# A change to a kernel

A Trainium2 kernel in raw Bass. Each change is traced through the code before it is run; then its result is given, and at the end why.

## The inputs

From the reference program:

~~~python
kernel_name = 'mk_flamingo_gated_d4_seqx_r4_9761d4'
~~~

The reference program's inputs, by name, type and shape:

~~~text
x: float32 [4, 512, 256]
ctx_1024: float32 [4, 512, 256]
mask_SxS2_bk1: bool [512, 512]
mask_Bx1xSxS2_ik1: int32 [4, 1, 512, 512]
g_xattn: float32 [4]
g_ffn: float32 [4]
L0_xattn_Wq: float32 [256, 256]
L0_xattn_bq: float32 [256]
L0_xattn_Wk: float32 [256, 256]
L0_xattn_bk: float32 [256]
L0_xattn_Wv: float32 [256, 256]
L0_xattn_bv: float32 [256]
L0_xattn_Wo: float32 [256, 256]
L0_xattn_bo: float32 [256]
L0_ffn_router_w: float32 [16, 256]
L0_ffn_router_b: float32 [16]
L0_ffn_expert_w: float32 [16, 256, 256]
L1_xattn_Wv: float32 [16, 16]
L1_xattn_Wk: float32 [16, 16]
L1_xattn_Wq: float32 [16, 16]
L1_xattn_Wo: float32 [256, 256]
L1_xattn_bo: float32 [256]
L1_ffn_ln1_weight: float32 [256]
L1_ffn_ln1_bias: float32 [256]
L1_ffn_ln2_weight: float32 [256]
L1_ffn_ln2_bias: float32 [256]
L1_ffn_qkv_weight: float32 [384, 256]
L1_ffn_proj_weight: float32 [256, 256]
L1_ffn_router_weight: float32 [256, 8]
L1_ffn_moe_w1: float32 [8, 256, 512]
L1_ffn_moe_w2: float32 [8, 512, 256]
L2_xattn_w1_w: float32 [256, 256]
L2_xattn_w1_b: float32 [256]
L2_xattn_w2_w: float32 [256, 512]
L2_xattn_w2_b: float32 [256]
L2_ffn_router_w: float32 [8, 256]
L2_ffn_router_b: float32 [8]
L2_ffn_w1: float32 [8, 2048, 256]
L2_ffn_b1: float32 [8, 2048]
L2_ffn_w2: float32 [8, 256, 1024]
L2_ffn_b2: float32 [8, 256]
L3_xattn_Wq: float32 [256, 256]
L3_xattn_bq: float32 [256]
L3_xattn_Wk: float32 [256, 256]
L3_xattn_bk: float32 [256]
L3_xattn_Wv: float32 [256, 256]
L3_xattn_bv: float32 [256]
L3_xattn_Wo: float32 [256, 256]
L3_xattn_bo: float32 [256]
L3_ffn_q_node_w: float32 [15, 256]
L3_ffn_q_node_b: float32 [15]
L3_ffn_q_w1: float32 [16, 256, 64]
L3_ffn_q_b1: float32 [16, 64]
L3_ffn_q_w2: float32 [16, 64, 256]
L3_ffn_q_b2: float32 [16, 256]
L3_ffn_k_node_w: float32 [15, 256]
L3_ffn_k_node_b: float32 [15]
L3_ffn_k_w1: float32 [16, 256, 64]
L3_ffn_k_b1: float32 [16, 64]
L3_ffn_k_w2: float32 [16, 64, 256]
L3_ffn_k_b2: float32 [16, 256]
L3_ffn_v_node_w: float32 [15, 256]
L3_ffn_v_node_b: float32 [15]
L3_ffn_v_w1: float32 [16, 256, 64]
L3_ffn_v_b1: float32 [16, 64]
L3_ffn_v_w2: float32 [16, 64, 256]
L3_ffn_v_b2: float32 [16, 256]
~~~

## The kernel

This version passes the check below. Parts that the changes do not touch are left out, as marked.

~~~python
from contextlib import ExitStack
import concourse.bass as bass
# ... lines 3 to 8 stand in the diff
P = 128
B, S, D = 4, 512, 256
TILES = B * S // P
TPB = S // P
DC = D // P
H, HD = 16, 16
GH = 4
# ... lines 16 to 18 left out
MASKED = -(2.0 ** 100)
Q_PART = (0, 0, 1, 1, 0, 2)
K_PART = (0, 1, 0, 1, 2, 0)
# ... lines 22 to 27 stand in the diff
        self.nc, self.name, self.ctx, self.sems = nc, name, ExitStack(), []
    def __enter__(self):
        return self
# ... lines 31 to 35 left out
    def sb(self, name, shape, dt=F32):
        return self.ctx.enter_context(self.nc.sbuf_tensor(f"{self.name}_{name}", shape, dt))
    def ps(self, name, shape, dt=F32):
        return self.ctx.enter_context(self.nc.psum_tensor(f"{self.name}_{name}", shape, dt))
    def sem(self, name):
        s = self.nc.alloc_semaphore(f"{self.name}_{name}")
        self.sems.append(s)
        return s
class Held:
    pass
def at(i, n=1):
    return slice(i, i + n) if isinstance(i, int) else bass.ds(i, n)
def load_stage(nc, k, a):
    with Stage(nc, "load") as st:
        loaded, tanh_done, cast_done = st.sem("loaded"), st.sem("tanh_done"), st.sem("cast_done")
# ... lines 51 to 53 left out
            def _(sp):
                sp.dma_start(k.X[:], a["x"].rearrange("(t p) d -> p t d", p=P)).then_inc(loaded, DMA)
                sp.dma_start(graw[:], a["gates"]).then_inc(loaded, DMA)
                sp.dma_start(k.ident[:], a["ident"]).then_inc(loaded, DMA)
                sp.wait_ge(loaded, 3 * DMA)
            @block.scalar
            def _(act):
                act.wait_ge(loaded, 3 * DMA)
                act.activation(k.tg[:], graw[:], ACT.Tanh).then_inc(tanh_done, 1)
                act.wait_ge(tanh_done, 1)
            @block.vector
            def _(dve):
                dve.wait_ge(loaded, 3 * DMA)
                dve.tensor_copy(k.ident_bf[:], k.ident[:]).then_inc(cast_done, 1)
                dve.wait_ge(cast_done, 1)
def layernorm_stage(nc, k, name, src, dst, dst_T, affine=None):
    with Stage(nc, name) as st:
# ... lines 71 to 77 left out
        tp = st.ps("tp", [P, 4, 512])
        stat_step, aggr_done, std_done = st.sem("stat_step"), st.sem("aggr_done"), st.sem("std_done")
        scale_step, norm_done, tp_full = st.sem("scale_step"), st.sem("norm_done"), st.sem("tp_full")
# ... lines 81 to 85 left out
                def _(sp):
                    for j in range(2):
                        sp.dma_start(wb[:, j, :], affine[j]).then_inc(wb_loaded, DMA)
# ... lines 89 to 140 left out
        parts = st.sb("parts", [P, 4, 3, S], BF16)
# ... lines 142 to 149 left out
        w_loaded, ctx_loaded, v_full, v_evac = (st.sem(n) for n in ("w_loaded", "ctx_loaded", "v_full", "v_evac"))
# ... lines 151 to 259 left out
def attention_core(nc, k, name, vp, atn, qk_dram, scale, selsum, bo, gate, mask=None, tril2=None):
    AV0, EXP0, S0, M0, AVS0, ONE = 3, 2, 2, 1, 2, 1
    with Stage(nc, name) as st:
        rows = mask[0].shape[1] // TPB if mask else 1
# ... lines 264 to 272 left out
        sel = st.sb("sel", [P, GH])
# ... lines 274 to 282 left out
        ps_st = st.ps("st", [P, 4, S])
# ... lines 284 to 291 left out
        loaded = [st.sem(f"stack_loaded{u}") for u in range(2)]
# ... lines 293 to 308 left out
        with nc.Block() as block:
# ... lines 310 to 342 left out
            def _(pe):
# ... lines 344 to 416 left out
                def body(it, first, last):
                    G = 2 * it
# ... lines 419 to 488 left out
                def evacuate(G, u):
                    act.wait_ge(av_done, 2 * G + 2 + AV0)
                    act.wait_ge(atn_done, G - 1 + AVS0)
                    act.copy(avs[u][:], ps_av[:]).then_inc(av_evac, 1)
# ... lines 493 to 574 left out
def attention_out(nc, k, name, atn, wo, gate):
    with Stage(nc, name) as st:
        w = st.sb("w", [P, GROUPS, D])
        po = st.ps("po", [P, 8, 512])
        w_loaded, out_full, out_evac = st.sem("w_loaded"), st.sem("out_full"), st.sem("out_evac")
        with nc.Block() as block:
            @block.sync
            def _(sp):
                sp.dma_start(w[:], wo).then_inc(w_loaded, DMA)
# ... lines 584 to 594 left out
            def _(dve):
                for t in range(TILES):
                    dve.wait_ge(out_full, t + 1)
                    dve.scalar_tensor_tensor(out=k.X[:, t, :], in0=po[:, t % 8, 0:D], scalar=k.tg[:, gate:gate + 1],
                                             in1=k.X[:, t, :], op0=ALU.mult, op1=ALU.add).then_inc(out_evac, 1)
# ... lines 600 to 610 left out
class Chain:
    def __init__(self, eng, sem, base=0):
        self.eng, self.sem, self.base, self.n = eng, sem, base, 0
# ... lines 614 to 617 left out
def over(x, n):
    return x.unsqueeze(2).broadcast_to([x.shape[0], x.shape[1], n])
def transpose_stage(nc, k, name, src, dst_T):
    with Stage(nc, name) as st:
        tp = st.ps("tp", [P, 4, 512])
        tp_full, act_evac, dve_evac = st.sem("tp_full"), st.sem("act_evac"), st.sem("dve_evac")
        def bank(n):
            return dst_T[:, n % DC, (n // DC) * S:(n // DC + 1) * S], tp[:, n % 4, :]
        with nc.Block() as block:
            @block.tensor
            def _(pe):
                for n in range(DC * B):
# ... lines 630 to 634 left out
                    mm.then_inc(tp_full, 1)
            @block.scalar
            def _(act):
                for n in range(0, DC * B, 2):
                    act.wait_ge(tp_full, n + 1)
                    act.copy(*bank(n)).then_inc(act_evac, 1)
            @block.vector
            def _(dve):
# ... lines 643 to 649 stand in the diff
        rbb = st.sb("rbb", [P, E])
        ranks = st.sb("ranks", [P, E])
        lg, pr, work, sel, one, tmp = (st.sb(n, [P, TILES, E]) for n in ("lg", "pr", "work", "sel", "one", "tmp"))
# ... lines 653 to 673 stand in the diff
                for t in range(TILES):
# ... lines 675 to 684 stand in the diff
                act.activation(pr[:], lg[:], ACT.Exp).then_inc(exp_done, 1)
            @block.vector
            def _(dve):
                do = Chain(dve, step)
                def row_sum(out, x):
                    do(dve.tensor_reduce(out, x, AX.X, ALU.add))
                dve.wait_ge(loaded, n_loads * DMA)
# ... lines 692 to 694 left out
                dve.tensor_tensor(lg[:], lg[:], over(m[:], E), ALU.subtract).then_inc(shifted, 1)
                dve.wait_ge(exp_done, 1)
                if kind == "probs":
                    row_sum(s[:], pr[:])
                    do(dve.reciprocal(r[:], s[:]))
# ... lines 700 to 735 stand in the diff
    with Stage(nc, name) as st:
# ... lines 737 to 743 stand in the diff
                    sp.dma_start(w[:, c], expert_w[:, c * P:(c + 1) * P, :].rearrange("e p n -> p e n")).then_inc(w_loaded, DMA)
            @block.tensor
            def _(pe):
                pe.wait_ge(w_loaded, DC * DMA)
                with pe.Fori(0, E // 2) as pair:
                    for t in range(TILES):
                        pe.wait_ge(evac, TILES * pair + t + 1)
# ... lines 751 to 755 left out
            def _(dve):
                dve.sem_inc(evac, BANKS)
                with dve.Fori(0, E // 2) as pair:
                    for t in range(TILES):
                        dve.wait_ge(full, TILES * pair + t + 1)
                        dve.scalar_tensor_tensor(out=k.X[:, t, :], in0=po[:, t % BANKS, 0:D], scalar=gates[:, t, bass.ds(2 * pair, 1)],
                                                 in1=k.X[:, t, :], op0=ALU.mult, op1=ALU.add).then_inc(x_step, 1)
# ... lines 763 to 857 stand in the diff
        gT = st.sb("gT", [E, TILES, P])
        tp = st.ps("tp", [E, TILES, P])
        po = st.ps("po", [P, 4, 512])
        loaded, t_full, t_evac, o_full, o_evac = (st.sem(n) for n in ("loaded", "t_full", "t_evac", "o_full", "o_evac"))
        with nc.Block() as block:
            @block.sync
            def _(sp):
                sp.dma_start(b2s[:], b2).then_inc(loaded, DMA)
            @block.tensor
            def _(pe):
# ... lines 868 to 872 left out
                for t in range(TILES):
                    if t >= 4:
                        pe.wait_ge(o_evac, t - 3)
                    pe.matmul(po[:, t % 4, 0:D], gT[:, t, :], b2s[:], start=True, stop=True).then_inc(o_full, 1)
            @block.vector
            def _(dve):
                dve.wait_ge(t_full, 1)
                dve.tensor_copy(gT[:], tp[:]).then_inc(t_evac, 1)
                for t in range(TILES):
                    dve.wait_ge(o_full, t + 1)
                    dve.tensor_tensor(k.X[:, t, :], po[:, t % 4, 0:D], k.X[:, t, :], ALU.add).then_inc(o_evac, 1)
def expert_layer_0(nc, k, a):
    layernorm_stage(nc, k, "l0f_ln", k.X, k.XN, k.XNT)
    with ExitStack() as ctx:
        gates = ctx.enter_context(nc.sbuf_tensor("l0f_gates", [P, TILES, 16], F32))
        router_stage(nc, k, "l0f_r", a, k.XNT, a["r0w"], a["r0b"], 16, 6, "probs", 4, gates)
        linear_experts_stage(nc, k, "l0f_e", a["e0w"], gates, 16)
# ... lines 890 to 899 stand in the diff
        po = st.ps("po", [P, 4, 512])
        loaded, full, evac = st.sem("loaded"), st.sem("full"), st.sem("evac")
        with nc.Block() as block:
            @block.sync
            def _(sp):
                sp.dma_start(w[:], w_dram.rearrange("(c p) n -> p c n", p=P)).then_inc(loaded, DMA)
# ... lines 906 to 915 left out
            def _(act):
                for t in range(TILES):
                    act.wait_ge(full, t + 1)
                    act.copy(qkv[:, t, :], po[:, t % 4, 0:width]).then_inc(evac, 1)
def short_attention_stage(nc, k, name, qkv, ao):
    KV, QH = 4, 4
# ... lines 922 to 924 left out
    with Stage(nc, name) as st:
        prod = st.sb("prod", [P, 2, KV, QH, HD])
        sc = st.sb("sc", [P, TPB, B, B, H])
        m, s, r = (st.sb(n, [P, TPB * B, H]) for n in ("m", "s", "r"))
        step, prod_full, prod_used, shifted, exp_done, p_ready, ao_step = (
            st.sem(n) for n in ("step", "prod_full", "prod_used", "shifted", "exp_done", "p_ready", "ao_step"))
# ... lines 931 to 936 left out
        with nc.Block() as block:
# ... lines 938 to 957 left out
            def _(act):
                act.wait_ge(shifted, 1)
                act.activation(sc3, sc3, ACT.Exp, scale=HD ** -0.5).then_inc(exp_done, 1)
            @block.vector
            def _(dve):
# ... lines 963 to 975 left out
                dve.tensor_tensor(sc3, sc3, over_keys(m[:]), ALU.subtract).then_inc(shifted, 1)
# ... lines 977 to 979 left out
                dve.tensor_tensor(sc3, sc3, over_keys(r[:]), ALU.mult).then_inc(p_ready, 1)
                with dve.Fori(0, TPB) as a:
                    for n, (sq, t) in enumerate(PAIRS_CAUSAL):
                        dve.wait_ge(prod_full, NP_ * a + NP_ * TPB + n + 1)
                        out = ao5[:, sq, bass.ds(a, 1)].rearrange("p a g h d -> p (a g h d)")
                        src = prod[:, n % 2].rearrange("p g h d -> p (g h d)")
                        if t == 0:
                            dve.tensor_scalar(out, src, 1.0, None, ALU.mult).then_inc(prod_used, 1)
                        else:
# ... lines 989 to 996 stand in the diff
        layernorm_stage(nc, k, "l1f_ln1", k.XN, y, k.XNT, affine=(a["ln1w"], a["ln1b"]))
        with ExitStack() as inner:
            qkv = inner.enter_context(nc.sbuf_tensor("l1f_qkv", [P, TILES, 384], F32))
            qkv_stage(nc, k, "l1f_qkv_s", a["qkvw"], qkv, 384)
            short_attention_stage(nc, k, "l1f_sa", qkv, y[:])
        transpose_stage(nc, k, "l1f_t", y, k.XNT)
# ... lines 1003 to 1011 stand in the diff
        po = st.ps("po", [P, 4, 512])
        loaded, full, evac = st.sem("loaded"), st.sem("full"), st.sem("evac")
        with nc.Block() as block:
            @block.sync
            def _(sp):
                sp.dma_start(w[:], w_dram.rearrange("(c p) n -> p c n", p=P)).then_inc(loaded, DMA)
# ... lines 1018 to 1027 left out
            def _(dve):
                for t in range(TILES):
                    dve.wait_ge(full, t + 1)
                    dve.tensor_tensor(acc[:, t, :], po[:, t % 4, 0:D], acc[:, t, :], ALU.add).then_inc(evac, 1)
def add_scaled_stage(nc, k, name, src, gate):
    with Stage(nc, name) as st:
        done = st.sem("done")
        with nc.Block() as block:
            @block.vector
            def _(dve):
                dve.scalar_tensor_tensor(out=k.X[:].rearrange("p t d -> p (t d)"), in0=src.rearrange("p t d -> p (t d)"),
                                         scalar=k.tg[:, gate:gate + 1], in1=k.X[:].rearrange("p t d -> p (t d)"),
                                         op0=ALU.mult, op1=ALU.add).then_inc(done, 1)
                dve.wait_ge(done, 1)
# ... lines 1042 to 1053 left out
        (qb_ready, s_full, negm_done, nbias_done, exp_done, t_full, t_evac, o_full, o_evac, r_step, tick) = (
            st.sem(n) for n in ("qb_ready", "s_full", "negm_done", "nbias_done", "exp_done", "t_full", "t_evac",
                                "o_full", "o_evac", "r_step", "tick"))
# ... lines 1057 to 1139 left out
        bias = st.sb("bias", [P, DC])
        po = st.ps("po", [P, 4, 512])
        loaded, full, evac = st.sem("loaded"), st.sem("full"), st.sem("evac")
        with nc.Block() as block:
            @block.sync
            def _(sp):
                sp.dma_start(w[:], w_dram.rearrange("(c p) n -> p c n", p=P)).then_inc(loaded, DMA)
                sp.dma_start(bias[:], bias_dram).then_inc(loaded, DMA)
# ... lines 1148 to 1167 left out
        bias = st.sb("bias", [P, D])
        po = st.ps("po", [P, 4, 512])
        loaded, full, evac, step = st.sem("loaded"), st.sem("full"), st.sem("evac"), st.sem("step")
        with nc.Block() as block:
            @block.sync
            def _(sp):
                sp.dma_start(w[:], w_dram.rearrange("(c p) n -> p c n", p=P)).then_inc(loaded, DMA)
                sp.dma_start(bias[:], bias_dram).then_inc(loaded, DMA)
# ... lines 1176 to 1198 left out
        def sb(name):
            return ctx.enter_context(nc.sbuf_tensor("l2x_" + name, [P, DC, B * S], F32))
        qT, ctxT, v = sb("qT"), sb("ctxT"), ctx.enter_context(nc.sbuf_tensor("l2x_v", [P, TILES, D], F32))
        with Stage(nc, "l2x_ld") as st:
            loaded = st.sem("loaded")
            with nc.Block() as block:
                @block.sync
                def _(sp):
                    sp.dma_start(ctxT[:], a["ctxT"].rearrange("(c p) n -> p c n", p=P)).then_inc(loaded, DMA)
                    sp.dma_start(v[:], a["ctx"].rearrange("(t p) d -> p t d", p=P)).then_inc(loaded, DMA)
                    sp.wait_ge(loaded, 2 * DMA)
# ... lines 1210 to 1213 left out
def tree_stage(nc, k, name, a, node_w, node_b, sel_T, sel_Tb):
    NODES, LEAVES = 15, 16
# ... lines 1216 to 1220 left out
        ps = st.ps("ps_n", [P, TILES, NODES])
        tp = st.ps("tp", [LEAVES, TILES, P])
        loaded, full, step, sel_done, t_full = (st.sem(n) for n in ("loaded", "full", "step", "sel_done", "t_full"))
        with nc.Block() as block:
            @block.sync
            def _(sp):
                sp.dma_start(w[:], node_w.rearrange("(c p) e -> p c e", p=P)).then_inc(loaded, DMA)
                sp.dma_start(nb[:], node_b).then_inc(loaded, DMA)
# ... lines 1229 to 1257 left out
def leaves_stage(nc, k, name, a, w1, b1, w2, b2, sel_T, sel_Tb, dst, feature_major):
    FC = 8
    LEAVES = 16
    with Stage(nc, name) as st:
        w1s = st.sb("w1", [P, DC, FC * P])
        w2s = st.sb("w2", [P, FC, D])
        b1s = st.sb("b1", [P, FC])
# ... lines 1265 to 1269 left out
        ht = st.sb("ht", [P, FC, S])
        ph = st.ps("ph", [P, 2, S])
        pm = st.ps("pm", [P, 2, S])
        po = st.ps("po", [P, 4, 512])
        loaded, spread_done, selb_ready, h_full, relu_done, h_ready, o_full, o_evac, tick = (
            st.sem(n) for n in ("loaded", "spread_done", "selb_ready", "h_full", "relu_done", "h_ready", "o_full", "o_evac", "tick"))
# ... lines 1276 to 1287 left out
            def _(pool):
                with pool.Fori(0, B) as b:
                    pool.wait_ge(o_full, NO * b)
                    pool.sem_inc(tick, 1)
                    pool.tensor_copy(selb[:], sel_T[:, bass.ds(b * S, S)]).then_inc(selb_ready, 1)
# ... lines 1293 to 1342 left out
def scale_values_stage(nc, k, name, v, gate):
    with Stage(nc, name) as st:
        done = st.sem("done")
        with nc.Block() as block:
            @block.vector
            def _(dve):
                dve.tensor_scalar(v, v, k.tg[:, gate:gate + 1], None, ALU.mult).then_inc(done, 1)
                dve.wait_ge(done, 1)
def tree_layer(nc, k, a):
    layernorm_stage(nc, k, "l3f_ln", k.X, k.XN, k.XNT)
    with ExitStack() as ctx:
        def sb(name, shape, dt=F32):
            return ctx.enter_context(nc.sbuf_tensor("l3f_" + name, shape, dt))
# ... lines 1356 to 1373 left out
                                a["b3o"], HD ** -0.5, 3, tril2=a["tril2"]),
        lambda: tree_layer(nc, k, a),
    ]
# ... lines 1377 to 1392 stand in the diff
        p = f"L3_ffn_{x}_"
        a |= {f"t{x}nw": T(n[p + "node_w"]), f"t{x}nb": all_rows(n[p + "node_b"]), f"t{x}w1": n[p + "w1"],
              f"t{x}b1": columns(n[p + "b1"].reshape(-1)), f"t{x}w2": n[p + "w2"], f"t{x}b2": n[p + "b2"]}
    a["spread"] = np.kron(np.eye(16, dtype=f32), np.ones((1, 64), f32))
    return a
_OUT = (B, S, D)
def build(nc, a, out, stop=99):
    k = Held()
    with ExitStack() as ctx:
        k.X = ctx.enter_context(nc.sbuf_tensor("X", [P, TILES, D], F32))
        norm = ctx.enter_context(nc.sbuf_tensor("norm", [P, 2 * TILES * D], F32))
        k.XN = norm[:, 0:TILES * D].rearrange("p (t d) -> p t d", t=TILES)
        k.XNT = norm[:, TILES * D:].rearrange("p (c n) -> p c n", c=DC)
        k.ATN = norm[:].rearrange("p (g n) -> p g n", g=B * GROUPS)
        k.tg = ctx.enter_context(nc.sbuf_tensor("tg", [P, 8], F32))
# ... lines 1408 to 1413 stand in the diff
                                    a["b0o"], HD ** -0.5, 0, mask=(a["m0"], a["m0T"], False)),
        ] + more_stages(nc, k, a)
        for n, stage in enumerate(stages):
# ... lines 1417 to 1419 left out
def store_stage(nc, k, out):
    with Stage(nc, "store") as st:
        stored = st.sem("stored")
        with nc.Block() as block:
            @block.sync
            def _(sp):
                sp.dma_start(out.rearrange("b (t p) d -> p (b t) d", p=P), k.X[:]).then_inc(stored, DMA)
                sp.wait_ge(stored, DMA)
def lay_out(v):
# ... lines 1429 to 1431 left out
    def all_rows(x):
        return np.ascontiguousarray(np.broadcast_to(x.reshape(1, -1), (P, x.size)))
# ... lines 1434 to 1444 left out
    def T(x):
        return np.ascontiguousarray(np.swapaxes(x, -1, -2))
# ... lines 1447 to 1449 left out
    zero = np.zeros(D, f32)
# ... lines 1451 to 1470 left out
          "zero_rows": all_rows(zero), "w1o": strips(T(n[p + "Wo"])), "b1o": all_rows(n[p + "bo"])}
# ... lines 1472 to 1483 left out
~~~

## The check

Each version is built for the chip and then run in the instruction-level simulator with its race detector on. The run must end, and the outputs must be finite and agree with the reference within bounds. A version can fail by a data race, a semaphore race, a deadlock, NaN or inf, wrong values, a read of memory that it has not written, or a refusal by the build. The simulator fills memory that was never written with NaN and refuses most reads of bytes that still belong to an earlier tile. The race detector takes semaphore waits and drains, with what follows from them, as order. Queue order serves between TensorE's matmuls and transposes, except in the row-tile case below; on another engine it does not order a compute instruction's write after an earlier compute instruction's read, whatever the distance. It also counts as data races, when nothing orders them, two engines on one PSUM bank and 32-partition quadrant, reads included; two matmuls from different row tiles of one tiling mode into one bank and quadrant; and two Pool instructions in which different Q7 cores both read or both write the same 16 partitions, the cores being counted from each operand's start partition. A wait on an engine's compute instruction covers its earlier compute instructions. Most reads of SBUF or PSUM bytes last written under another tensor's name are refused, padding included.

## Change 1, to the kernel above

~~~diff
--- before.py
+++ after.py
@@ -3,6 +3,7 @@
 from concourse import mybir
 F32 = mybir.dt.float32
 BF16 = mybir.dt.bfloat16
+U32 = mybir.dt.uint32
 ALU = mybir.AluOpType
 ACT = mybir.ActivationFunctionType
 AX = mybir.AxisListType
@@ -22,6 +23,9 @@
 PAIRS = len(Q_PART)
 STACK = PAIRS * HD
 MROWS = 2
+CAPACITY = 640
+GROUP = 512
+FILL_ROWS = 15 * GROUP
 DMA = 16
 class Stage:
     def __init__(self, nc, name):
@@ -643,7 +647,7 @@
                 for n in range(1, DC * B, 2):
                     dve.wait_ge(tp_full, n + 1)
                     dve.tensor_copy(*bank(n)).then_inc(dve_evac, 1)
-def router_stage(nc, k, name, a, src_T, rw, rb, E, K, kind, gate_col, gates, capacity=None):
+def router_stage(nc, k, name, a, src_T, rw, rb, E, K, kind, gate_col, gates, floor=True, pick=None):
     EPS = 1e-10
     with Stage(nc, name) as st:
         w = st.sb("w", [P, DC, E])
@@ -653,21 +657,13 @@
         m, s, r = (st.sb(n, [P, TILES]) for n in ("m", "s", "r"))
         ps = st.ps("ps_lg", [P, TILES, E])
         loaded, lg_full, step, shifted, exp_done = (st.sem(n) for n in ("loaded", "lg_full", "step", "shifted", "exp_done"))
-        if capacity:
-            before = st.sb("before", [P, P])
-            ones = st.sb("ones", [P, P])
-            cum = st.sb("cum", [P, TILES, E])
-            ps_rank = st.ps("ps_rank", [P, TILES, E])
-            sel_done, rank_full = st.sem("sel_done"), st.sem("rank_full")
-        n_loads = 3 + (1 if capacity else 0)
+        n_loads = 3
         with nc.Block() as block:
             @block.sync
             def _(sp):
                 sp.dma_start(w[:], rw.rearrange("(c p) e -> p c e", p=P)).then_inc(loaded, DMA)
                 sp.dma_start(rbb[:], rb).then_inc(loaded, DMA)
                 sp.dma_start(ranks[:], a[f"ranks{E}"]).then_inc(loaded, DMA)
-                if capacity:
-                    sp.dma_start(before[:], a["before"]).then_inc(loaded, DMA)
             @block.tensor
             def _(pe):
                 pe.wait_ge(loaded, n_loads * DMA)
@@ -675,10 +671,6 @@
                     for c in range(DC):
                         mm = pe.matmul(ps[:, t, :], src_T[:, c, t * P:(t + 1) * P], w[:, c, :], start=c == 0, stop=c == DC - 1)
                 mm.then_inc(lg_full, 1)
-                if capacity:
-                    pe.wait_ge(sel_done, 1)
-                    pe.matmul(ps_rank[:], before[:], sel[:], start=True, stop=False)
-                    pe.matmul(ps_rank[:], ones[:], cum[:], start=False, stop=True).then_inc(rank_full, 1)
             @block.scalar
             def _(act):
                 act.wait_ge(shifted, 1)
@@ -700,36 +692,29 @@
                     do(dve.tensor_tensor(pr[:], pr[:], over(r[:], E), ALU.mult))
                 do(dve.tensor_copy(work[:], pr[:] if kind == "probs" else lg[:]))
                 do(dve.memset(sel[:], 0.0))
-                for _i in range(K):
+                for i in range(K):
                     do(dve.tensor_reduce(m[:], work[:], AX.X, ALU.max))
                     do(dve.tensor_tensor(one[:], work[:], over(m[:], E), ALU.is_equal))
                     do(dve.tensor_tensor(one[:], one[:], ranks[:].unsqueeze(1).broadcast_to([P, TILES, E]), ALU.mult))
                     do(dve.tensor_reduce(m[:], one[:], AX.X, ALU.max))
                     do(dve.tensor_tensor(one[:], one[:], over(m[:], E), ALU.is_equal))
                     do(dve.tensor_tensor(sel[:], sel[:], one[:], ALU.add))
+                    if pick is not None:
+                        do(dve.tensor_copy(pick[:, i], one[:]))
                     do(dve.scalar_tensor_tensor(out=work[:], in0=one[:], scalar=MASKED, in1=work[:], op0=ALU.mult, op1=ALU.add))
                 do(dve.tensor_tensor(tmp[:], pr[:], sel[:], ALU.mult))
                 row_sum(s[:], tmp[:])
-                if kind == "probs" and not capacity:
+                if kind == "probs" and floor:
                     do(dve.tensor_scalar(s[:], s[:], EPS, None, ALU.add))
                 do(dve.reciprocal(r[:], s[:]))
                 do(dve.tensor_tensor(tmp[:], tmp[:], over(r[:], E), ALU.mult))
-                if kind == "probs" and not capacity:
+                if kind == "probs" and floor:
                     row_sum(s[:], tmp[:])
                     do(dve.tensor_scalar(r[:], s[:], EPS, None, ALU.max))
                     do(dve.reciprocal(m[:], r[:]))
                     do(dve.tensor_tensor(tmp[:], tmp[:], over(m[:], E), ALU.mult))
                     do(dve.tensor_scalar(s[:], s[:], EPS, k.tg[:, gate_col:gate_col + 1], ALU.mult, ALU.mult))
                     do(dve.tensor_tensor(k.X[:], k.X[:], over(s[:], D), ALU.add))
-                if capacity:
-                    do(dve.memset(ones[:], 1.0))
-                    do(dve.memset(cum[:, 0, :], 0.0))
-                    for t in range(1, TILES):
-                        do(dve.tensor_tensor(cum[:, t, :], cum[:, t - 1, :], sel[:, t - 1, :], ALU.add))
-                    dve.sem_inc(sel_done, 1)
-                    dve.wait_ge(rank_full, 1)
-                    do(dve.tensor_scalar(one[:], ps_rank[:], float(capacity), None, ALU.is_lt))
-                    do(dve.tensor_tensor(tmp[:], tmp[:], one[:], ALU.mult))
                 do(dve.tensor_scalar(gates[:], tmp[:], k.tg[:, gate_col:gate_col + 1], None, ALU.mult))
 def linear_experts_stage(nc, k, name, expert_w, gates, E):
     BANKS = 8
@@ -737,7 +722,13 @@
         w = st.sb("w", [P, DC, E, D])
         po = st.ps("po", [P, BANKS, 512])
         w_loaded, full, evac, x_step = (st.sem(n) for n in ("w_loaded", "full", "evac", "x_step"))
-        with nc.Block() as block:
+        FILLS = 4
+        zero = st.sb("zero", [P, FILL_ROWS * D // (P * FILLS)])
+        zero_ready, filled = st.sem("zero_ready"), st.sem("filled")
+        with nc.Block() as block:
+            @block.gpsimd
+            def _(pool):
+                pool.memset(zero[:], 0.0).then_inc(zero_ready, 1)
             @block.sync
             def _(sp):
                 for c in range(DC):
@@ -763,95 +754,272 @@
                         dve.wait_ge(x_step, TILES * pair + t + 1)
                         dve.scalar_tensor_tensor(out=k.X[:, t, :], in0=po[:, t % BANKS, D:2 * D], scalar=gates[:, t, bass.ds(2 * pair + 1, 1)],
                                                  in1=k.X[:, t, :], op0=ALU.mult, op1=ALU.add).then_inc(evac, 1)
-def moe_stage(nc, k, name, src_T, w1, w2, b1, gates, E, FC, gated):
-    OB, HB = 4, 2
-    NW = 2 if gated else 1
-    F = NW * FC * P
-    with Stage(nc, name) as st:
-        w1s = [st.sb(f"w1_{u}", [P, DC, F]) for u in range(2)]
-        w2s = [st.sb(f"w2_{u}", [P, FC, D]) for u in range(2)]
-        b1s = st.sb("b1", [P, E, NW * FC]) if gated else None
-        ht = st.sb("ht", [P, FC, S])
-        sg = st.sb("sg", [P, 2, S]) if gated else None
-        ph = [st.ps(f"ph{n}", [P, HB, S]) for n in range(NW)]
-        po = st.ps("po", [P, OB, 512])
-        w_loaded = [st.sem(f"w_loaded{u}") for u in range(2)]
-        b_loaded, h_full, act_done, h_ready, o_full, o_evac = (
-            st.sem(n) for n in ("b_loaded", "h_full", "act_done", "h_ready", "o_full", "o_evac"))
-        hidden_ready = h_ready if gated else act_done
-        def load(sp, u, e):
-            one = bass.ds(e, 1) if not isinstance(e, int) else slice(e, e + 1)
-            sp.dma_start(w1s[u][:], w1[one].rearrange("e (c p) f -> p (e c) f", p=P)).then_inc(w_loaded[u], DMA)
-            sp.dma_start(w2s[u][:], w2[one].rearrange("e (j p) n -> p (e j) n", p=P)).then_inc(w_loaded[u], DMA)
+class Plan:
+    def __init__(self, nc, ctx, name, E, GS, capacity):
+        def sb(n, shape, dt=F32):
+            return ctx.enter_context(nc.sbuf_tensor(f"{name}_{n}", shape, dt))
+        self.E, self.GS, self.capacity = E, GS, capacity
+        self.NG = E if capacity else (2 * B * S + E * (GS - 1)) // GS
+        self.pick = sb("pick", [P, 2, TILES, E])
+        self.weight = sb("weight", [P, 2, TILES])
+        self.to = sb("to", [P, 2 * TILES], U32)
+        self.back = self.to
+        if capacity:
+            self.back = sb("back", [P, 2 * TILES], U32)
+        else:
+            self.w_row = sb("w_row", [P, self.NG], U32)
+def slots_stage(nc, k, name, a, plan, gates):
+    E, GS, NG = plan.E, plan.GS, plan.NG
+    with Stage(nc, name) as st:
+        before = st.sb("before", [P, P])
+        ones = st.sb("ones", [P, P])
+        sel, slot, fits, prod = (st.sb(n, [P, TILES, E]) for n in ("sel", "slot", "fits", "prod"))
+        cum = st.sb("cum", [P, TILES + 1, E])
+        to, ok = st.sb("to", [P, 2, TILES]), st.sb("ok", [P, 2, TILES])
+        base = st.sb("base", [P, E])
+        ps_rank = st.ps("ps_rank", [P, TILES, E])
+        ps_count = st.ps("ps_count", [P, E])
+        loaded, step, sel_done, rank_full = (st.sem(n) for n in ("loaded", "step", "sel_done", "rank_full"))
+        if plan.capacity:
+            spare = st.sb("spare", [P, 2, TILES])
+        else:
+            count, need, more = st.sb("count", [P, E]), st.sb("need", [P, E]), st.sb("more", [P, E])
+            end = st.sb("end", [P, E])
+            index = st.sb("index", [P, NG])
+            lane = st.sb("lane", [P, 1])
+            past = st.sb("past", [P, NG, E])
+            row = st.sb("row", [P, NG])
         with nc.Block() as block:
             @block.sync
             def _(sp):
-                if gated:
-                    sp.dma_start(b1s[:], b1).then_inc(b_loaded, DMA)
-                load(sp, 0, 0)
-                load(sp, 1, 1)
-                with sp.Fori(0, E // 2 - 1) as ep:
-                    for u in range(2):
-                        sp.wait_ge(o_full, 2 * TILES * ep + TILES * u + TILES)
-                        load(sp, u, 2 * ep + (2 + u))
+                sp.dma_start(before[:], a["before"]).then_inc(loaded, DMA)
+                if plan.capacity:
+                    sp.dma_start(base[:], a["first_slots"]).then_inc(loaded, DMA)
+                    sp.dma_start(spare[:], a["spare_slots"]).then_inc(loaded, DMA)
+                else:
+                    sp.dma_start(index[:], a["index"][:, 0:NG]).then_inc(loaded, DMA)
+                    sp.dma_start(lane[:], a["lane"]).then_inc(loaded, DMA)
             @block.tensor
             def _(pe):
-                with pe.Fori(0, E // 2) as ep:
-                    for u in range(2):
-                        with pe.Fori(0, B) as b:
-                            pe.wait_ge(w_loaded[u], 2 * DMA * ep + 2 * DMA)
-                            chunk = 2 * B * ep + B * u + b
-                            for j in range(FC):
-                                pe.wait_ge(hidden_ready, FC * chunk + j + 1)
-                                for n in range(NW):
-                                    for c in range(DC):
-                                        mm = pe.matmul(ph[n][:, j % HB, :], w1s[u][:, c, (n * FC + j) * P:(n * FC + j + 1) * P],
-                                                       src_T[:, c, bass.ds(S * b, S)], start=c == 0, stop=c == DC - 1)
-                                mm.then_inc(h_full, 1)
-                            for t in range(TPB):
-                                pe.wait_ge(hidden_ready, FC * chunk + FC + HB)
-                                pe.wait_ge(o_evac, TPB * chunk + t + 1)
-                                for j in range(FC):
-                                    mm = pe.matmul(po[:, t % OB, 0:D], ht[:, j, t * P:(t + 1) * P], w2s[u][:, j, :],
-                                                   start=j == 0, stop=j == FC - 1)
-                                mm.then_inc(o_full, 1)
+                pe.wait_ge(loaded, 3 * DMA)
+                pe.wait_ge(sel_done, 1)
+                pe.matmul(ps_rank[:], before[:], sel[:], start=True, stop=False)
+                mm = pe.matmul(ps_rank[:], ones[:], cum[:, 0:TILES, :], start=False, stop=True)
+                if not plan.capacity:
+                    mm = pe.matmul(ps_count[:], ones[:], cum[:, TILES, :], start=True, stop=True)
+                mm.then_inc(rank_full, 1)
+            @block.vector
+            def _(dve):
+                do = Chain(dve, step)
+                do(dve.memset(ones[:], 1.0))
+                do(dve.memset(cum[:, 0, :], 0.0))
+                do(dve.tensor_tensor(sel[:], plan.pick[:, 0], plan.pick[:, 1], ALU.add))
+                for t in range(TILES):
+                    do(dve.tensor_tensor(cum[:, t + 1, :], cum[:, t, :], sel[:, t, :], ALU.add))
+                dve.sem_inc(sel_done, 1)
+                dve.wait_ge(loaded, 3 * DMA)
+                dve.wait_ge(rank_full, 1)
+                if plan.capacity:
+                    do(dve.tensor_scalar(fits[:], ps_rank[:], float(GS), None, ALU.is_lt))
+                    do(dve.tensor_tensor(gates[:], gates[:], fits[:], ALU.mult))
+                else:
+                    do(dve.tensor_copy(count[:], ps_count[:]))
+                    do(dve.tensor_scalar(need[:], count[:], 0.0, None, ALU.is_gt))
+                    for n in range(1, B * S // GS):
+                        do(dve.tensor_scalar(more[:], count[:], float(n * GS), None, ALU.is_gt))
+                        do(dve.tensor_tensor(need[:], need[:], more[:], ALU.add))
+                    do(dve.tensor_copy(end[:, 0:1], need[:, 0:1]))
+                    for e in range(1, E):
+                        do(dve.tensor_tensor(end[:, e:e + 1], end[:, e - 1:e], need[:, e:e + 1], ALU.add))
+                    do(dve.tensor_tensor(base[:], end[:], need[:], ALU.subtract))
+                    do(dve.tensor_scalar(base[:], base[:], float(GS), None, ALU.mult))
+                    do(dve.tensor_tensor(past[:], end[:].unsqueeze(1).broadcast_to([P, NG, E]), over(index[:], E), ALU.is_le))
+                    do(dve.tensor_reduce(row[:], past[:], AX.X, ALU.add))
+                    do(dve.tensor_scalar(row[:], row[:], float(E - 1), float(P), ALU.min, ALU.mult))
+                    do(dve.tensor_scalar(row[:], row[:], lane[:, 0:1], None, ALU.add))
+                    do(dve.tensor_copy(plan.w_row[:], row[:]))
+                do(dve.tensor_tensor(slot[:], ps_rank[:], base[:].unsqueeze(1).broadcast_to([P, TILES, E]), ALU.add))
+                for i in range(2):
+                    for what, out in [(gates, plan.weight), (slot, to)] + ([(fits, ok)] if plan.capacity else []):
+                        do(dve.tensor_tensor(prod[:], plan.pick[:, i], what[:], ALU.mult))
+                        do(dve.tensor_reduce(out[:, i, :], prod[:], AX.X, ALU.add))
+                flat = to[:].rearrange("p i t -> p (i t)")
+                if plan.capacity:
+                    do(dve.tensor_tensor(to[:], to[:], ok[:], ALU.mult))
+                    do(dve.tensor_copy(plan.back[:], flat))
+                    do(dve.tensor_scalar(ok[:], ok[:], -1.0, 1.0, ALU.mult, ALU.add))
+                    do(dve.tensor_tensor(ok[:], ok[:], spare[:], ALU.mult))
+                    do(dve.tensor_tensor(to[:], to[:], ok[:], ALU.add))
+                do(dve.tensor_copy(plan.to[:], flat))
+def grouped_experts_stage(nc, k, name, src, plan, w_rows, FC, gated):
+    GS, NG = plan.GS, plan.NG
+    GT = GS // P
+    NW = 2 if gated else 1
+    NB = -(-GS // 512)
+    BW = GS // NB
+    HB = 2 if gated else 4
+    F = NW * FC * P
+    TP = [(c, t, min(t + 4, GT)) for c in range(DC) for t in range(0, GT, 4)]
+    NTP = len(TP)
+    STEPS = FC * NB
+    LOOPS = (NG - 2) // 2
+    with Stage(nc, name) as st:
+        w = [st.sb(f"w{u}", [P, w_rows.shape[1]]) for u in range(2)]
+        w1 = [x[:, 0:DC * F].rearrange("p (c f) -> p c f", c=DC) for x in w]
+        w2 = [x[:, DC * F:DC * F + FC * D].rearrange("p (j n) -> p j n", j=FC) for x in w]
+        b1 = [x[:, DC * F + FC * D:] for x in w]
+        xg = [st.sb(f"xg{u}", [P, GT, D]) for u in range(2)]
+        xT = [st.sb(f"xT{u}", [P, DC, GS]) for u in range(2)]
+        y = [st.sb(f"y{u}", [P, GT, D]) for u in range(2)]
+        ht = st.sb("ht", [P, FC, GS])
+        sg = st.sb("sg", [P, 2, GS]) if gated else None
+        ph = [st.ps(f"ph{n}", [P, HB, 512]) for n in range(NW)]
+        po = st.ps("po", [P, 2, 512])
+        tp = st.ps("tp", [P, 2, 512])
+        w_loaded = [st.sem(f"w_loaded{u}") for u in range(2)]
+        x_loaded = [st.sem(f"x_loaded{u}") for u in range(2)]
+        scattered, tp_full, tp_evac, h_full, act_done, h_ready, o_full, y_ready, y_stored, y_free = (st.sem(n) for n in (
+            "scattered", "tp_full", "tp_evac", "h_full", "act_done", "h_ready", "o_full", "y_ready", "y_stored", "y_free"))
+        hidden_ready = h_ready if gated else act_done
+        def groups(eng, body):
+            with eng.Fori(0, LOOPS) as it:
+                for u in range(2):
+                    body(2 * it + u, u, it)
+            for g in range(2 * LOOPS, NG):
+                body(g, g % 2, g // 2)
+        with nc.Block() as block:
+            @block.sync
+            def _(sp):
+                def load_w(g, u):
+                    sp.dma_start(w[u][:], w_rows[at(P * g, P), :]).then_inc(w_loaded[u], DMA)
+                def load_x(g, u):
+                    sp.dma_start(xg[u][:], k.slot_x[at(GS * g, GS), :].rearrange("(t p) d -> p t d", p=P)).then_inc(x_loaded[u], DMA)
+                if plan.capacity:
+                    load_w(0, 0)
+                    load_w(1, 1)
+                sp.sem_inc(y_free, 2)
+                sp.wait_ge(scattered, 2 * TILES * DMA)
+                load_x(0, 0)
+                load_x(1, 1)
+                def body(g, u, turn):
+                    more = not (isinstance(g, int) and g + 2 >= NG)
+                    if more:
+                        sp.wait_ge(tp_full, NTP * g + NTP)
+                        load_x(g + 2, u)
+                    sp.wait_ge(y_ready, GT * g + GT + 2)
+                    sp.dma_start(k.slot_y[at(GS * g, GS), :].rearrange("(t p) d -> p t d", p=P), y[u][:]).then_inc(y_stored, DMA)
+                    if plan.capacity and more:
+                        load_w(g + 2, u)
+                    sp.wait_ge(y_stored, DMA * g + DMA)
+                    sp.sem_inc(y_free, 1)
+                groups(sp, body)
+            @block.gpsimd
+            def _(pool):
+                def gather_w(g):
+                    pool.indirect_dma_start(w[g % 2][:], None, w_rows,
+                                            bass.IndirectOffsetOnAxis(plan.w_row[:, g:g + 1], 0)).then_inc(w_loaded[g % 2], DMA)
+                if not plan.capacity:
+                    gather_w(0)
+                    gather_w(1)
+                for n in range(2 * TILES):
+                    pool.indirect_dma_start(k.slot_x, bass.IndirectOffsetOnAxis(plan.to[:, n:n + 1], 0),
+                                            src[:, n % TILES, :], None).then_inc(scattered, DMA)
+                pool.wait_ge(scattered, 2 * TILES * DMA)
+                if not plan.capacity:
+                    for g in range(2, NG):
+                        pool.wait_ge(o_full, GT * (g - 1))
+                        gather_w(g)
+            @block.tensor
+            def _(pe):
+                def transposes(g, u, turn):
+                    pe.wait_ge(x_loaded[u], DMA * turn + DMA)
+                    for n, (c, t0, t1) in enumerate(TP):
+                        pe.wait_ge(tp_evac, NTP * g + n + 1)
+                        for t in range(t0, t1):
+                            mm = pe.transpose(tp[:, n % 2, (t - t0) * P:(t - t0 + 1) * P], xg[u][:, t, c * P:(c + 1) * P], k.ident[:])
+                        mm.then_inc(tp_full, 1)
+                def body(g, u, turn):
+                    pe.wait_ge(w_loaded[u], DMA * turn + DMA)
+                    pe.wait_ge(tp_evac, NTP * g + NTP + 2)
+                    for s in range(STEPS):
+                        j, b = divmod(s, NB)
+                        pe.wait_ge(hidden_ready, STEPS * g + s + 1)
+                        for n in range(NW):
+                            for c in range(DC):
+                                mm = pe.matmul(ph[n][:, s % HB, 0:BW], w1[u][:, c, (n * FC + j) * P:(n * FC + j + 1) * P],
+                                               xT[u][:, c, b * BW:(b + 1) * BW], start=c == 0, stop=c == DC - 1)
+                        mm.then_inc(h_full, 1)
+                    if not (isinstance(g, int) and g + 1 >= NG):
+                        transposes(g + 1, 1 - u, turn + u)
+                    pe.wait_ge(hidden_ready, STEPS * g + STEPS + HB)
+                    for t in range(GT):
+                        pe.wait_ge(y_ready, GT * g + t + 1)
+                        for j in range(FC):
+                            mm = pe.matmul(po[:, (GT * u + t) % 2, 0:D], ht[:, j, t * P:(t + 1) * P], w2[u][:, j, :],
+                                           start=j == 0, stop=j == FC - 1)
+                        mm.then_inc(o_full, 1)
+                transposes(0, 0, 0)
+                groups(pe, body)
             @block.scalar
             def _(act):
                 act.sem_inc(act_done, HB)
-                if gated:
-                    act.wait_ge(b_loaded, DMA)
-                with act.Fori(0, E) as e:
-                    with act.Fori(0, B) as b:
-                        chunk = B * e + b
-                        for j in range(FC):
-                            act.wait_ge(h_full, FC * chunk + j + 1)
-                            if gated:
-                                act.wait_ge(h_ready, FC * chunk + j + 1)
-                                act.activation(sg[:, j % 2, :], ph[0][:, j % HB, :], ACT.Silu,
-                                               bias=b1s[:, bass.ds(e, 1), j:j + 1].rearrange("p e j -> p (e j)")).then_inc(act_done, 1)
-                            else:
-                                act.activation(ht[:, j, :], ph[0][:, j % HB, :], ACT.Gelu_apprx_tanh).then_inc(act_done, 1)
-            @block.vector
-            def _(dve):
-                dve.sem_inc(o_evac, OB)
+                act.sem_inc(tp_evac, 2)
+                def evacuate(g, u):
+                    for n, (c, t0, t1) in enumerate(TP):
+                        act.wait_ge(tp_full, NTP * g + n + 1)
+                        act.copy(xT[u][:, c, t0 * P:t1 * P], tp[:, n % 2, 0:(t1 - t0) * P]).then_inc(tp_evac, 1)
+                def body(g, u, turn):
+                    for s in range(STEPS):
+                        j, b = divmod(s, NB)
+                        act.wait_ge(h_full, STEPS * g + s + 1)
+                        if gated:
+                            act.wait_ge(h_ready, STEPS * g + s + 1)
+                            act.activation(sg[:, s % 2, :], ph[0][:, s % HB, 0:BW], ACT.Silu, bias=b1[u][:, j:j + 1]).then_inc(act_done, 1)
+                        else:
+                            act.activation(ht[:, j, b * BW:(b + 1) * BW], ph[0][:, s % HB, 0:BW], ACT.Gelu_apprx_tanh).then_inc(act_done, 1)
+                    if not (isinstance(g, int) and g + 1 >= NG):
+                        evacuate(g + 1, 1 - u)
+                evacuate(0, 0)
+                groups(act, body)
+            @block.vector
+            def _(dve):
+                dve.sem_inc(y_ready, 2)
                 if gated:
                     dve.sem_inc(h_ready, HB)
-                    dve.wait_ge(b_loaded, DMA)
-                with dve.Fori(0, E) as e:
-                    with dve.Fori(0, B) as b:
-                        chunk = B * e + b
-                        if gated:
-                            for j in range(FC):
-                                dve.wait_ge(act_done, FC * chunk + j + 1 + HB)
-                                dve.scalar_tensor_tensor(out=ht[:, j, :], in0=ph[1][:, j % HB, :],
-                                                         scalar=b1s[:, bass.ds(e, 1), FC + j:FC + j + 1].rearrange("p e j -> p (e j)"),
-                                                         in1=sg[:, j % 2, :], op0=ALU.add, op1=ALU.mult).then_inc(h_ready, 1)
-                        for t in range(TPB):
-                            dve.wait_ge(o_full, TPB * chunk + t + 1)
-                            x = k.X[:, bass.ds(TPB * b + t, 1), :].rearrange("p t d -> p (t d)")
-                            dve.scalar_tensor_tensor(out=x, in0=po[:, t % OB, 0:D],
-                                                     scalar=gates[:, bass.ds(TPB * b + t, 1), bass.ds(e, 1)].rearrange("p t e -> p (t e)"),
-                                                     in1=x, op0=ALU.mult, op1=ALU.add).then_inc(o_evac, 1)
+                def body(g, u, turn):
+                    if gated:
+                        for s in range(STEPS):
+                            dve.wait_ge(act_done, STEPS * g + s + 1 + HB)
+                            dve.scalar_tensor_tensor(out=ht[:, s, :], in0=ph[1][:, s % HB, 0:BW], scalar=b1[u][:, FC + s:FC + s + 1],
+                                                     in1=sg[:, s % 2, :], op0=ALU.add, op1=ALU.mult).then_inc(h_ready, 1)
+                    dve.wait_ge(y_free, g + 1)
+                    for t in range(GT):
+                        dve.wait_ge(o_full, GT * g + t + 1)
+                        dve.tensor_copy(y[u][:, t, :], po[:, (GT * u + t) % 2, 0:D]).then_inc(y_ready, 1)
+                groups(dve, body)
+def combine_stage(nc, k, name, plan):
+    BATCH = 4
+    with Stage(nc, name) as st:
+        back = k.ATN.rearrange("p g n -> p (g n)").rearrange("p (n d) -> p n d", d=D)
+        got = [st.sem(f"got{b}") for b in range(2 * TILES // BATCH)]
+        done = st.sem("done")
+        with nc.Block() as block:
+            @block.gpsimd
+            def _(pool):
+                for n in range(2 * TILES):
+                    pool.indirect_dma_start(back[:, n, :], None, k.slot_y[0:plan.NG * plan.GS, :],
+                                            bass.IndirectOffsetOnAxis(plan.back[:, n:n + 1], 0)).then_inc(got[n // BATCH], DMA)
+            @block.vector
+            def _(dve):
+                for n in range(2 * TILES):
+                    i, t = divmod(n, TILES)
+                    if n % BATCH == 0:
+                        dve.wait_ge(got[n // BATCH], BATCH * DMA)
+                    if i == 1:
+                        dve.wait_ge(done, t + 1)
+                    dve.scalar_tensor_tensor(out=k.X[:, t, :], in0=back[:, n, :], scalar=plan.weight[:, i, t:t + 1],
+                                             in1=k.X[:, t, :], op0=ALU.mult, op1=ALU.add).then_inc(done, 1)
+                dve.wait_ge(done, 2 * TILES)
 def gated_bias_stage(nc, k, name, gates, b2, E):
     with Stage(nc, name) as st:
         b2s = st.sb("b2", [E, D])
@@ -890,10 +1058,13 @@
 def expert_layer_2(nc, k, a):
     layernorm_stage(nc, k, "l2f_ln", k.X, k.XN, k.XNT)
     with ExitStack() as ctx:
+        plan = Plan(nc, ctx, "l2f", 8, GROUP, False)
         gates = ctx.enter_context(nc.sbuf_tensor("l2f_gates", [P, TILES, 8], F32))
-        router_stage(nc, k, "l2f_r", a, k.XNT, a["r2w"], a["r2b"], 8, 2, "logits", 6, gates)
+        router_stage(nc, k, "l2f_r", a, k.XNT, a["r2w"], a["r2b"], 8, 2, "logits", 6, gates, pick=plan.pick)
+        slots_stage(nc, k, "l2f_s", a, plan, gates)
         gated_bias_stage(nc, k, "l2f_b", gates, a["e2b2"], 8)
-        moe_stage(nc, k, "l2f_e", k.XNT, a["e2w1"], a["e2w2"], a["e2b1"], gates, 8, 8, True)
+        grouped_experts_stage(nc, k, "l2f_e", k.XN, plan, a["e2rows"], 8, True)
+        combine_stage(nc, k, "l2f_c", plan)
 def qkv_stage(nc, k, name, w_dram, qkv, width):
     with Stage(nc, name) as st:
         w = st.sb("w", [P, DC, width])
@@ -989,8 +1160,7 @@
                             dve.wait_ge(prod_used, NP_ * a + NP_ * TPB + n + 2)
                             dve.tensor_tensor(out, out, src, ALU.add).then_inc(prod_used, 1)
 def expert_layer_1(nc, k, a):
-    E, CAP = 8, 640
-    GATE = 5
+    E, GATE = 8, 5
     with ExitStack() as ctx:
         y = ctx.enter_context(nc.sbuf_tensor("l1f_y", [P, TILES, D], F32))
         layernorm_stage(nc, k, "l1f_ln", k.X, k.XN, k.XNT)
@@ -1003,9 +1173,12 @@
         project_add_stage(nc, k, "l1f_pr", a["projw"], k.XN)
         layernorm_stage(nc, k, "l1f_ln2", k.XN, y, k.XNT, affine=(a["ln2w"], a["ln2b"]))
         gates = ctx.enter_context(nc.sbuf_tensor("l1f_gates", [P, TILES, E], F32))
-        router_stage(nc, k, "l1f_r", a, k.XNT, a["r1w"], a["zero_rows"][:, 0:E], E, 2, "probs", GATE, gates, capacity=CAP)
+        plan = Plan(nc, ctx, "l1f", E, CAPACITY, True)
+        router_stage(nc, k, "l1f_r", a, k.XNT, a["r1w"], a["zero_rows"][:, 0:E], E, 2, "probs", GATE, gates, floor=False, pick=plan.pick)
+        slots_stage(nc, k, "l1f_s", a, plan, gates)
         add_scaled_stage(nc, k, "l1f_x", k.XN, GATE)
-        moe_stage(nc, k, "l1f_e", k.XNT, a["e1w1"], a["e1w2"], None, gates, E, 4, False)
+        grouped_experts_stage(nc, k, "l1f_e", y, plan, a["e1rows"], 4, False)
+        combine_stage(nc, k, "l1f_c", plan)
 def project_add_stage(nc, k, name, w_dram, acc):
     with Stage(nc, name) as st:
         w = st.sb("w", [P, DC, D])
@@ -1377,16 +1550,26 @@
 def more_layout(n, all_rows, columns, T):
     import numpy as np
     f32 = np.float32
+    def expert_rows(w1, w2, b1=None):
+        E = w1.shape[0]
+        parts = [w1.reshape(E, DC, P, -1).transpose(0, 2, 1, 3), w2.reshape(E, -1, P, D).transpose(0, 2, 1, 3)]
+        if b1 is not None:
+            parts.append(b1.reshape(E, -1, P).transpose(0, 2, 1))
+        return np.concatenate([x.reshape(E * P, -1) for x in parts], 1)
     a = {f"ranks{E}": all_rows(np.arange(E, 0, -1).astype(f32)) for E in (8, 16)}
     a["before"] = np.triu(np.ones((P, P), f32), 1)
     a |= {"r0w": T(n["L0_ffn_router_w"]), "r0b": all_rows(n["L0_ffn_router_b"]), "e0w": n["L0_ffn_expert_w"]}
-    a |= {"r2w": T(n["L2_ffn_router_w"]), "r2b": all_rows(n["L2_ffn_router_b"]), "e2w1": T(n["L2_ffn_w1"]),
-          "e2w2": T(n["L2_ffn_w2"]), "e2b1": n["L2_ffn_b1"].reshape(8, 16, P).transpose(2, 0, 1), "e2b2": n["L2_ffn_b2"]}
+    a |= {"r2w": T(n["L2_ffn_router_w"]), "r2b": all_rows(n["L2_ffn_router_b"]), "e2b2": n["L2_ffn_b2"],
+          "e2rows": expert_rows(T(n["L2_ffn_w1"]), T(n["L2_ffn_w2"]), n["L2_ffn_b1"])}
     p = "L1_ffn_"
     for x in ("ln1", "ln2"):
         a |= {x + "w": all_rows(n[p + x + "_weight"]), x + "b": all_rows(n[p + x + "_bias"])}
     a |= {"qkvw": T(n[p + "qkv_weight"]), "projw": T(n[p + "proj_weight"]), "r1w": n[p + "router_weight"],
-          "e1w1": n[p + "moe_w1"], "e1w2": n[p + "moe_w2"]}
+          "e1rows": expert_rows(n[p + "moe_w1"], n[p + "moe_w2"])}
+    a["first_slots"] = all_rows((CAPACITY * np.arange(8)).astype(f32))
+    a["spare_slots"] = (8 * CAPACITY + np.arange(2 * B * S)).reshape(2, TILES, P).transpose(2, 0, 1).astype(f32)
+    a["index"] = all_rows(np.arange(TILES).astype(f32))
+    a["lane"] = np.arange(P).astype(f32).reshape(P, 1)
     p = "L2_xattn_"
     a |= {"w2x1": T(n[p + "w1_w"]), "b2x1": columns(n[p + "w1_b"]), "w2x2": T(n[p + "w2_w"]), "b2x2": all_rows(n[p + "w2_b"])}
     for x in "qkv":
@@ -1408,6 +1591,8 @@
         k.ident = ctx.enter_context(nc.sbuf_tensor("ident_f32", [P, P], F32))
         k.ident_bf = ctx.enter_context(nc.sbuf_tensor("ident_bf", [P, P], BF16))
         k.qk_dram = nc.dram_tensor("qk_parts", [2, 3, B * GROUPS, GH, HD, S], BF16, kind="Internal").ap()
+        k.slot_x = nc.dram_tensor("slot_x", [8 * CAPACITY + 2 * B * S, D], F32, kind="Internal").ap()
+        k.slot_y = nc.dram_tensor("slot_y", [FILL_ROWS, D], F32, kind="Internal").ap()
         load_stage(nc, k, a)
         stages = [
             lambda: attention_layer(nc, k, "l0x", a, a["w0q"], a["w0k"], a["w0v"], a["b0q"], a["b0k"], a["b0v"], a["w0o"],
~~~

### Trace

1. Hunks in diff order.
- Constants: `U32`, `CAPACITY = 640`, `GROUP = 512`, `FILL_ROWS = 15 * GROUP` = 7680.
- `router_stage`: the capacity branch goes (`before`, `ones`, `cum`, `ps_rank`, `sel_done`, `rank_full`). `floor` and `pick` arrive, and `n_loads = 3`.
- `linear_experts_stage`: new `zero` [128, 3840], semaphores `zero_ready` and `filled`, and a Pool memset.
- `moe_stage` is replaced by `Plan`, `slots_stage`, `grouped_experts_stage` and `combine_stage`.
- `expert_layer_2` and `expert_layer_1` call the new stages.
- `more_layout`: packed expert rows, `first_slots`, `spare_slots`, `index`, `lane`.
- `build`: DRAM `slot_x` with 5120 + 4096 = 9216 rows, `slot_y` with 7680 rows.

2. Router. Three loads remain and `n_loads` is 3, so PE and DVE wait for 48. Both `sel_done` and `rank_full` went with their waits. `pick[:, i]` is used only with K = 2, so i is 0 or 1 in a [P, 2, 16, 8] buffer; layer 0 passes no pick. Each copy goes through `Chain`, whose body is left out, like its neighbours. No `ones` buffer is read without a writer. This closes.

3. `linear_experts_stage`. Who reads `zero`? The added lines are `pool.memset(zero[:], 0.0).then_inc(zero_ready, 1)` and nothing more. The SP loop `for c in range(DC): sp.dma_start(w[:, c], ...)` is unchanged context. No printed line waits on `zero_ready`, none increments `filled`, and no DMA takes `zero` as source. The omitted lines are the same as before the change, when these names did not exist, so they cannot use them. The size fits: 3840 * 4 = 15,360 bytes beside 32 KiB of weights, 16 KiB of X and 32 KiB of `norm`. A memset of [P, 3840] is legal on Pool. It remains open what was to be filled; `FILL_ROWS` times D divided by `P * FILLS` is exactly a quarter of 7680 rows of D. The question goes to step 6.

4. `slots_stage`, capacity case. Loads are `before`, `base`, `spare`: 48. `cum[:, 0]` is set, then `cum[:, t + 1]` for t = 0..15 covers 17 entries. `sem_inc(sel_done, 1)` follows the chain. PE waits for loads and `sel_done`, then issues two fp32 matmuls of 128 columns into one bank, start True then False, one accumulation group. `ps_count` is another tensor, with its own start. DVE waits `rank_full` before reading PSUM. `fits`, `slot`, `to`, `ok` and `prod` are written before use. The first rank is strictly earlier tokens, so slots for expert e are 640e to 640e + 639. A dropped pick has to = 0 + spare in 5120..9215, within 9216 rows; its `back` is 0 and its weight 0. The indices are integers far below 2^24, so the conversion to U32 is exact. In the grouped case NG = (4096 + 8 * 511) // 512 = 15; `index` has 16 columns, enough for 15. This closes.

5. Expert stage, synchronisation, layer 1: GS = 640, GT = 5, NB = 2, BW = 320, STEPS = 8, NTP = 4, LOOPS = 3, groups 0..5 looped and 6, 7 tail.
- PSUM: `ph` 4 banks, `po` 2, `tp` 2, total 8. Gated: 2 + 2 + 2 + 2 = 8.
- SP at g = 0: waits `tp_full` 4 (transposes of group 0), then loads group 2 into `xg[0]`. The last loads are for group 7, from g = 5. With NG = 15, g = 12 loads 14 and g = 13 loads nothing.
- `w_loaded[0]` for group 2 is issued after `y_ready` 7, which needs all output matmuls of group 0; PE has by then passed its wait for 16, so no two transfers share a pending threshold. In the gathered case `o_full >= GT * (g - 1)` says the same about group g - 2.
- `tp`: the third transpose of group 0 waits `tp_evac` 3, i.e. the seed 2 plus one evacuation. Group 3's first waits 13 = 2 + 11 evacuations, freeing bank 0.
- `po`: bank (5u + t) % 2 has the parity of 5g + t; `y_ready` 5g + t + 1 minus the seed 2 gives the evacuation two tiles back. DVE's `o_full` wait is exact.
- `y`: for g = 2 DVE waits `y_free` 3, posted after `y_stored` 16, so the DMA of group 0 has landed.
- `ht` for g + 1 is written after an `h_full` of g + 1, which PE posts behind the output matmuls of g; the Trainium skill's TensorE page states that matmuls complete in program order.
- Deadlock candidate: PE wants `hidden_ready` 8g + 12 = 8g + 8 plus the seed 4, which ACT reaches before it evacuates group g + 1. ACT has all 8 `h_full` by then. But PE's transposes of g + 1 come first and need `tp_evac` for n = 2: ACT finishes its 8 activations, then evacuates. No cycle.

6. Expert stage, data. Who writes each row read by `load_x`? The only writer of `k.slot_x` is the scatter: `for n in range(2 * TILES): pool.indirect_dma_start(k.slot_x, ...plan.to[:, n:n + 1]...)`. 32 DMAs of 128 rows write 4096 rows at distinct slots. SP waits `scattered` 512 before loading, so order is right. The reader is `sp.dma_start(xg[u][:], k.slot_x[at(GS * g, GS), :]...)` for g = 0..7, covering rows 0..5119. Even with no drop, 5120 - 4096 = 1024 of them have no writer; drops raise that number. `slot_x` is `kind="Internal"`, so no host data fills it. The unused `zero` of step 3 has the shape of this fill, and its DMAs are nowhere. For every input, layer 1 reads at least 1024 rows that were never written.

7. Could the empty rows be harmless? They hold NaN in the simulator. The load copies them into `xg`, then `pe.transpose(..., xg[u][:, t, ...], k.ident[:])`, then matmuls and Gelu work on them. `combine_stage` gathers only filled slots, or row 0 with weight 0, so the values might not be picked up if transposes keep rows apart. That does not remove the reads themselves, which occur at the first `load_x` with an underfilled expert.

8. Layer 2: groups 15 * 512 = 7680 rows. Its assignments fill 4096, and layer 1 wrote others, possibly leaving still more holes. The SBUF rows of 6160 floats twice are 49,280 bytes; growth stays well below the limit. `combine_stage`: four gathers per semaphore, waited at 64; the second addition to `k.X[:, t]` waits `done` t + 1. `slot_y` rows 0..5119 are all stored before. This closes.

9. Weighing. Synchronisation, PSUM banks and indices close. One fault is certain on every schedule: the fill of `slot_x` is absent, so the first layer-1 group loads read DRAM that nobody wrote. Its symptom is NaN on the way, but the fault met first is the unwritten read. The forecast is a failure by reading never-written memory, with a NaN report as the near alternative.

Verdict before the run: it reads memory that it has not written, or goes out of bounds (chance of passing: 4 in 100).

### Result

The version produced NaN or inf.

~~~text
NonfiniteError: slot_x has 78080 nan elements, 47.65625%
~~~

## Trying a fix

Step 6 found this fault. The count 78080 is 305 rows of 256; as 47.65625% it belongs to one 640-row `load_x`, so that expert's group held 335 tokens. The repair supplies four `zero` DMAs into `k.slot_x`, counted on `filled`, before layer 1 scatters.

~~~diff
--- before.py
+++ after.py
@@ -734,4 +734,9 @@
                 for c in range(DC):
                     sp.dma_start(w[:, c], expert_w[:, c * P:(c + 1) * P, :].rearrange("e p n -> p e n")).then_inc(w_loaded, DMA)
+                rows = FILL_ROWS // FILLS
+                sp.wait_ge(zero_ready, 1)
+                for n in range(FILLS):
+                    sp.dma_start(k.slot_x[n * rows:(n + 1) * rows, :].rearrange("(p r) d -> p (r d)", p=P), zero[:]).then_inc(filled, DMA)
+                sp.wait_ge(filled, FILLS * DMA)
             @block.tensor
             def _(pe):
~~~

Each fill covers 1920 rows, 15 per partition, which is exactly the 3840 columns of `zero`; four cover rows 0 to 7679, all that either layer loads. SP waits for `zero_ready` before the reads and for `filled` at 64 before its block ends. The order before the layer 1 scatters rests on the end of the block, which is likely a barrier as for the other stages. A second fault in the later stages, hidden so far, is the main risk. Chance of passing: 90 in 100.

The patched version passed the check.

The pass confirms that defined padding rows were what layer 1's loads lacked, and that the wait for `filled` at 64 fits its four DMAs; the patched version was not run on a chip. It cures the fault and gives up no part of the change. SP now stays in that stage until the fill has landed. The forecast's "likely a barrier" is a guess at left-out lines, consistent with the pass but not shown by it alone.

## Why change 1 failed

The rule that decides the case comes from the check's statement: memory that was never written holds NaN, and a read of memory that the version has not written is a failure. The message shows that the load is refused for the NaN in its source, whether or not the value is used later. Before the change `moe_stage` ran every token through every expert from `src_T` in SBUF, so there was no padding row to define.

On a chip the outcome is unclear (not run): the combine takes no padding row with weight. Finite leftovers stay out of the other rows in `pe.transpose` even if it multiplies by the identity. Whether a leftover NaN would spread to other rows of its tile there is left open.

The trace in hindsight. Step 9's "a failure by reading never-written memory, with a NaN report as the near alternative" ranked the report wrongly: the message is a `NonfiniteError`. Step 6 decided it, with step 3 pointing to the missing fill.

Step 3 is also false in "`FILL_ROWS` times D divided by `P * FILLS` is exactly a quarter": that quotient is 3840, 1/512 of 1,966,080; the whole [128, 3840] buffer, 491,520 elements, is the quarter.

The result bears out step 7's last sentence: the padding is objected to at the load. Step 8 named possible holes in layer 2; the patched version has none in rows 0 to 7679. Step 2 rested on the left-out body of `Chain`.

To carry over. When a change packs rows into fixed-size groups in an Internal DRAM buffer, compare rows scattered with rows loaded, and find the instruction that fills the padding; a zero buffer that nothing reads and a semaphore that nothing waits on can point to a missing fill.
